# A change to a kernel

A Trainium2 kernel in raw Bass. Each change is traced through the code before it is run; then its result is given, and at the end why.

## The inputs

The reference program's inputs, by name, type and shape:

~~~text
x: float32 [16, 512, 512]
cond_2048: float32 [16, 1024]
mask_BxS_ik0: int32 [16, 512]
mask_BxSx1_fk1: float32 [16, 512, 1]
L0_cond_norm_scale: float32 [512]
L0_cond_norm_bias: float32 [512]
L0_cond_Wq: float32 [512, 512]
L0_cond_bq: float32 [512]
L0_cond_Wk: float32 [512, 512]
L0_cond_bk: float32 [512]
L0_cond_Wv: float32 [512, 512]
L0_cond_bv: float32 [512]
L0_cond_film_emb_W: float32 [1024, 1024]
L0_cond_film_emb_b: float32 [1024]
L0_cond_film_norm_scale: float32 [512]
L0_cond_film_norm_bias: float32 [512]
L0_cond_film_out_W: float32 [512, 512]
L0_cond_film_out_b: float32 [512]
L1_cond_ln_w: float32 [512]
L1_cond_ln_b: float32 [512]
L1_cond_Wq: float32 [512, 512]
L1_cond_bq: float32 [512]
L1_cond_Wk: float32 [512, 512]
L1_cond_bk: float32 [512]
L1_cond_Wv: float32 [512, 512]
L1_cond_bv: float32 [512]
L1_cond_W_emb: float32 [1024, 1024]
L1_cond_b_emb: float32 [1024]
L1_cond_ln2_w: float32 [512]
L1_cond_ln2_b: float32 [512]
L1_cond_W_out: float32 [512, 512]
L1_cond_b_out: float32 [512]
~~~

## The kernel

This version passes the check below. Parts that the changes do not touch are left out, as marked.

~~~python
from contextlib import ExitStack
import concourse.bass as bass
from concourse import mybir
F32, F16, BF16, I32 = mybir.dt.float32, mybir.dt.float16, mybir.dt.bfloat16, mybir.dt.int32
ALU = mybir.AluOpType
ACT = mybir.ActivationFunctionType
AX = mybir.AxisListType
P = 128
B, T, D, E = 16, 512, 512, 1024
NT, NC, NE = T // P, D // P, E // P
HEADS = (16, 8)
EPS = 1e-5
XS = 2048.0
PS = 16384.0
ROOT = 22.63
MASKED = -3.0e38
WK, WQ, WV, WO = range(4)
HI, LO = 0, 1
G, LNB, FS, FB, BK, BE = 0, 4, 8, 12, 16, 20
NV = 28
PRODUCTS = ((HI, HI), (HI, LO), (LO, HI))
PROJ, TR, TAIL = 0, 3, 5
def build(nc, x, cond, mask0, mask1, w, vec, out):
    with ExitStack() as ctx:
        def sb(name, shape, dt):
            return ctx.enter_context(nc.sbuf_tensor(name, shape, dt))
        def sem(name):
            return ctx.enter_context(nc.semaphore(name))
        wsp = [sb(f"wsp{L}", [P, 4, 2, NC, D], F16) for L in range(2)]
# ... lines 30 to 42 left out
        vtmp = sb("vtmp", [P, 2, D], F32)
        z = sb("z", [P, 3, T], F32)
        th = sb("th", [P, 2, T], F32)
        madd = sb("madd", [P, T], F32)
        bc = [sb(f"bc{L}", [P, 3, D], F32) for L in range(2)]
        diag = [sb(f"diag{L}", [P, D], BF16) for L in range(2)]
        ident = sb("ident", [P, P], F32)
        rows = sb("rows", [2 * NV, P], F32)
        cols = sb("cols", [P, 2 * NV], F32)
        embT = sb("embT", [P, NE, B], F32)
        tab = [sb(f"tab{L}", [P, B, 12], F32) for L in range(2)]
        film_t = sb("film_t", [P, 2, NC, B], F32)
        vms = sb("vms", [P, NT], F32)
        ghs = sb("ghs", [P, 8], F32)
        sc = [sb(f"sc{L}", [P, 40], F32) for L in range(2)]
        gs = sb("gs", [P, 4, NC], F32)
        gabs = sb("gabs", [P, NC], F32)
        kam = sb("kam", [P, 2, NC], F32)
        bkp = sb("bkp", [P, 2, NC], F32)
# ... lines 62 to 79 left out
        ps = ctx.enter_context(nc.psum_tensor("ps", [P, 8, 512], F32))
        AM, AR, S, INV = 0, 6, 12, 18
        CK, CQ, CV, CO, EPSY = 24, 25, 26, 27, 28
        TMP = 30
        FILM, VAL = 4, 5
        def raw(m):
            return wsp[1][:, m].rearrange("p a k n -> p (a k n)").bitcast(F32).rearrange("p (k n) -> p k n", k=NC)
        stage = (xr[1][:, :, :], xin[1][:, :, :])
        def wraw(L, m):
            return raw(m) if L == 0 else stage[m % 2]
        def quarter(i):
            return stage[i % 2].rearrange("p t n -> p (t n)").rearrange("p (k n) -> p k n", k=NE)
        s_x, s_rows, s_bc, s_small, s_mask, s_zero = sem("s_x"), sem("s_rows"), sem("s_bc"), sem("s_small"), sem("s_mask"), sem("s_zero")
        s_w0 = [sem(f"s_w0_{m}") for m in range(4)]
        s_stage = [sem("s_stageA"), sem("s_stageB")]
        s_store = [sem(f"s_store{t}") for t in range(NT)]
# ... lines 96 to 101 stand in the diff
        act_xhi, act_kf, act_ke, act_khi, act_qe, act_qhi, act_vhi = (sem(f"act_{n}") for n in ("xhi", "kf", "ke", "khi", "qe", "qhi", "vhi"))
        act_ahi, act_yh, act_z, act_th, act_hhi = (sem(f"act_{n}") for n in ("ahi", "yh", "z", "th", "hhi"))
        dve_xst, dve_xag, dve_xvar, dve_xh, dve_xlo = (sem(f"dve_{n}") for n in ("xst", "xag", "xvar", "xh", "xlo"))
        dve_kmax, dve_ksum, dve_klo, dve_kb, dve_kb1 = (sem(f"dve_{n}") for n in ("kmax", "ksum", "klo", "kb", "kb1"))
        dve_q, dve_qmax, dve_qs, dve_rq, dve_qlo = (sem(f"dve_{n}") for n in ("q", "qmax", "qs", "rq", "qlo"))
        dve_v, dve_vlo, dve_af, dve_alo = (sem(f"dve_{n}") for n in ("v", "vlo", "af", "alo"))
        dve_yst, dve_yag, dve_yvar, dve_ynb = (sem(f"dve_{n}") for n in ("yst", "yag", "yvar", "ynb"))
        dve_h, dve_o = sem("dve_h"), sem("dve_o")
        pool_vm, pool_gh, pool_km, pool_kn, pool_qs, pool_qn, pool_xr, pool_xstd, pool_ystd, pool_madd, pool_hlo = (
            sem(f"pool_{n}") for n in ("vm", "gh", "km", "kn", "qs", "qn", "xr", "xstd", "ystd", "madd", "hlo"))
        def c1(L, j):
            return sc[L][:, j:j + 1]
# ... lines 114 to 119 left out
        def reused(u, n):
            return not (isinstance(u, int) and u < n)
# ... lines 122 to 125 left out
        def _(sp):
            for t in range(NT):
                sp.sem_inc(s_store[t], 16)
            sp.dma_start(xin[0][:, :, :], x_rows[0]).then_inc(s_x, 16)
            for L in range(2):
                r = NV * L
# ... lines 132 to 138 stand in the diff
                    sp.dma_start(vtmp[0:B, 1, :], mask1).then_inc(s_small, 16)
                    sp.dma_start(z[0:B, 0:2, :].rearrange("p a n -> p (a n)"), cond).then_inc(s_small, 16)
                    sp.dma_start(madd[:, :].bitcast(I32), mask0[0:1, :].to_broadcast((P, T))).then_inc(s_mask, 16)
                    for L in range(2):
                        for j, name in enumerate(("bq", "bv", "bo")):
                            sp.dma_start(bc[L][:, j, :], vec[L][name].rearrange("(a n) -> a n", a=1).to_broadcast((P, D))).then_inc(s_bc, 16)
            def load_mask(u, L, b, tests):
                n0 = count(sp, 4 * u)
                n1 = count(sp, tests)
                sp.wait_ge(s_rows, 16 * 12)
                sp.wait_ge(pool_km, n0)
                sp.wait_ge(dve_kb, n1)
                if L == 1:
                    sp.dma_start(madd[:, :], mask1[bass.ds(b, 1), :].to_broadcast((P, T))).then_inc(s_mask, 16)
# ... lines 153 to 161 left out
            def load_stage(j):
                k = j - 2
                if 0 <= k < 4:
                    sp.wait_ge(pe_film, k + 1)
                elif 4 <= k < 8:
                    sp.wait_ge(act_whi, k + 1)
                    sp.wait_ge(dve_wlo, k + 1)
                    if k < 7:
                        sp.wait_ge(pe_bias, k)
                elif k >= 8:
                    sp.wait_ge(pe_film, k - 3)
                if 4 <= j < 8:
                    sp.dma_start(stage[j % 2], w[1][j - 4].rearrange("(k p) n -> p k n", p=P)).then_inc(s_stage[j % 2], 16)
                else:
                    L, q = (0, j) if j < 4 else (1, j - 8)
# ... lines 177 to 182 stand in the diff
                load_stage(j)
            load_mask(2, 1, 0, 2)
            def store(b, u):
                for t in range(NT):
                    n = count(sp, 4 * u + t + 1)
                    sp.wait_ge(s_rows, 16 * 12)
                    sp.wait_ge(dve_o, n)
                    sp.dma_start(out_rows[b][:, t, :], xr[1][:, t, :]).then_inc(s_store[t], 16)
            with sp.Fori(1, B - 1) as i:
# ... lines 192 to 201 left out
        def _(pool):
            def tt(o, a, b, op):
                return nc.gpsimd.tensor_tensor(o, a, b, op)
# ... lines 205 to 222 left out
            def bounds(L, js):
                for j in js:
                    pool.wait_ge(dve_am, 5 * L + j + 1)
                    pool.partition_all_reduce(c1(L, AR + j), c1(L, AM + j), P, bass.bass_isa.ReduceOp.max).then_inc(pool_am, 1)
            def mask_add(u, L):
# ... lines 228 to 230 left out
                if L == 0:
                    pool.tensor_scalar(madd[:, :], madd[:, :].bitcast(I32), 1.0, MASKED, ALU.is_equal, ALU.mult).then_inc(pool_madd, 1)
                else:
                    pool.tensor_scalar(madd[:, :], madd[:, :], 1.0, 1.0e6, ALU.subtract, ALU.mult).then_inc(pool_madd, 1)
            def x_std(u):
                pool.wait_ge(dve_xvar, u + 1)
                tt(xr_std[:, :], xvar[:, :], mhalf[:, :], ALU.pow).then_inc(pool_xstd, 1)
            def prepare(u, L, b):
                x_std(u)
                mask_add(u, L)
            def residual(u, L, b, t):
# ... lines 242 to 250 stand in the diff
                    if c == 0:
                        pool.wait_ge(pool_madd, u + 1)
                    tt(kf[:, c, :], kf[:, c, :], madd[:, :], ALU.add).then_inc(pool_km, 1)
                def key_norm(c):
# ... lines 255 to 258 left out
                    pool.tensor_scalar(kf[:, c, :], kf[:, c, :], rk[:, c:c + 1], PS, ALU.mult, ALU.mult).then_inc(pool_kn, 1)
                def query_shift(t):
                    pool.wait_ge(dve_qmax, 4 * u + t + 1)
                    tt(heads(qf[:, t, :], A[0]), heads(qf[:, t, :], A[0]), per_head(nqmax[:, t], A[0]), ALU.add).then_inc(pool_qs, 1)
                def query_norm(t):
                    pool.wait_ge(dve_rq, 4 * u + t + 1)
                    pool.wait_ge(act_qe, 4 * u + t + 1)
                    tt(heads(qf[:, t, :], A[0]), heads(qf[:, t, :], A[0]), per_head(rq[:, t], A[0]), ALU.mult).then_inc(pool_qn, 1)
                def h_lo(c):
                    pool.wait_ge(act_hhi, 4 * v + c + 1)
                    tt(hT[:, LO, c, :], z[:, c % 3, :], hT[:, HI, c, :], ALU.subtract).then_inc(pool_hlo, 1)
                def y_std(t):
# ... lines 271 to 292 stand in the diff
                    if not late:
                        residual(u, *A, 0)
                        residual(u, *A, 1)
# ... lines 296 to 304 left out
                if A:
                    if N:
                        x_std(u + 1)
                    key_mask(3)
                if Bu:
                    y_std(2)
                if A:
                    if not late:
# ... lines 313 to 318 stand in the diff
                    key_norm(1)
                    query_shift(1)
                    key_norm(2)
# ... lines 322 to 332 left out
                if Bu:
                    h_lo(2)
                    h_lo(3)
# ... lines 336 to 353 stand in the diff
                step(2 * i + 1, (0, i + 1), (1, i - 1), (1, i))
            step(30, (1, 14), (0, 15), None)
            prepare(31, 1, 15)
            step(31, (1, 15), (1, 14), None)
            step(32, None, (1, 15), None)
        @block.scalar
        def _(act):
            def split_weights(L, ms):
                for m in ms:
                    act.wait_ge(dve_scale, 4 * L + m + 1)
                    if L == 1:
                        act.wait_ge(pe_bias, 3)
                        act.wait_ge(dve_wlo, 4)
                    for k in range(NC):
                        last = nc.scalar.activation(wsp[L][:, m, HI, k, :], wraw(L, m)[:, k, :], ACT.Copy, scale=gs[:, m, k:k + 1])
                    last.then_inc(act_whi, 1)
            def prepare(u):
                for j in range(NC):
                    act.wait_ge(pe_xt, 4 * u + j + 1)
# ... lines 373 to 384 stand in the diff
                            act.wait_ge(pe_kt, 4 * u)
                    bias = kbias if A[0] == 0 else bkp[:, 1]
                    nc.scalar.activation(kf[:, c, :], ps[:, PROJ + c % 3, :], ACT.Identity, bias=bias[:, c:c + 1],
                                         scale=c1(A[0], CK)).then_inc(act_kf, 1)
                def key_exp(c):
                    act.wait_ge(dve_kmax, 4 * u + c + 1)
                    nc.scalar.activation(kf[:, c, :], kf[:, c, :], ACT.Exp, bias=nkmax[:, c:c + 1],
                                         accum_out=ksum[:, c:c + 1]).then_inc(act_ke, 1)
                def y_norm(t):
                    act.wait_ge(dve_ynb, 4 * v + t + 1)
                    if t == 0 and reused(u, 2):
                        act.wait_ge(pe_yt, 4 * v)
                    nc.scalar.activation(yh[:, t, :], ps[:, TAIL + (1 + t) % 3, :], ACT.Identity, bias=ynb[:, t:t + 1],
                                         scale=yr_std[:, t:t + 1]).then_inc(act_yh, 1)
# ... lines 399 to 401 left out
                def film_in(c):
# ... lines 403 to 407 left out
                    nc.scalar.activation(z[:, c % 3, :], ps[:, TR + c % 2, :], ACT.Identity, bias=ghs[:, 4 + c:5 + c],
                                         scale=ghs[:, c:c + 1]).then_inc(act_z, 1)
# ... lines 410 to 436 left out
                if Bu:
# ... lines 438 to 440 left out
                    nc.scalar.activation(As[:, HI, :], af[:, :], ACT.Copy).then_inc(act_ahi, 1)
                if A:
                    key_exp(0)
                    keys(1)
                    key_exp(1)
                    keys(2)
                if Bu:
                    y_norm(0)
                if A:
                    key_exp(2)
                    keys(3)
                if Bu:
                    y_norm(1)
# ... lines 454 to 459 stand in the diff
                    query_exp(0)
                    query_exp(1)
                if Bu:
# ... lines 463 to 491 left out
                    h_hi(3)
                if A:
                    v_hi(2)
# ... lines 495 to 515 stand in the diff
                step(2 * i + 1, (0, i + 1), (1, i - 1), (1, i))
            step(30, (1, 14), (0, 15), None)
            prepare(31)
            step(31, (1, 15), (1, 14), None)
            step(32, None, (1, 15), None)
        @block.vector
        def _(dve):
            ts, stt, tt = nc.vector.tensor_scalar, nc.vector.scalar_tensor_tensor, nc.vector.tensor_tensor
            steps = [0]
            def link(ins):
                steps[0] += 1
                ins.then_inc(dve_pro, 1)
                dve.wait_ge(dve_pro, steps[0])
            def power(L, src, j):
                bits = c1(L, TMP).bitcast(I32)
                link(ts(c1(L, TMP), src, 2.0 ** -20, None, ALU.max))
# ... lines 532 to 586 stand in the diff
                link(ins)
                for c in range(NC):
                    ts(tab[L][:, :, 4 + c], film_t[:, 0, c, :], cols[:, c0 + FS + c:c0 + FS + c + 1], 0.5, ALU.mult, ALU.mult)
                    ins = stt(film_t[:, 1, c, :], film_t[:, 0, c, :], cols[:, c0 + FB + c:c0 + FB + c + 1], film_t[:, 1, c, :], ALU.mult, ALU.add)
                link(ins)
                for c in range(NC):
                    ins = ts(tab[L][:, :, 8 + c], film_t[:, 1, c, :], 0.5, None, ALU.mult)
                link(ins)
                a, b = film_t[:, 0, :, :].rearrange("p c b -> p b c"), film_t[:, 1, :, :].rearrange("p c b -> p b c")
                gain, shift = tab[L][:, :, 4:8], tab[L][:, :, 8:12]
                link(stt(a, gain, -1.0, gain, ALU.mult, ALU.max))
                link(stt(b, shift, -1.0, shift, ALU.mult, ALU.max))
                link(ts(film_t[:, 1, :, :], film_t[:, 1, :, :], 2.0, None, ALU.mult))
                link(stt(film_t[:, 0, :, :], film_t[:, 0, :, :], 2.0 * ROOT, film_t[:, 1, :, :], ALU.mult, ALU.add))
                nc.vector.reduce_max(c1(L, AM + FILM), film_t[:, 0, :, :].rearrange("p c b -> p (c b)"), AX.X).then_inc(dve_am, 1)
                dve.wait_ge(pool_am, 5 * L + 5)
                power(L, c1(L, AR + FILM), FILM)
                link(ts(tab[L][:, :, 4:12], tab[L][:, :, 4:12], c1(L, S + FILM), None, ALU.mult))
                tt(c1(L, CO), c1(L, INV + WO), c1(L, INV + FILM), ALU.mult).then_inc(dve_film, 1)
                dve.wait_ge(dve_film, L + 1)
# ... lines 607 to 618 left out
            def x_norm(u, L, t):
                if t == 0:
                    dve.wait_ge(pool_xstd, u + 1)
                    if reused(u, 1):
                        dve.wait_ge(pe_xt, 4 * u)
                ts(xh[:, t, :], xin[L][:, t, :], xmv[:, t, 0:1], xr_std[:, t:t + 1], ALU.subtract, ALU.mult).then_inc(dve_xh, 1)
            def x_lo(u, j):
                dve.wait_ge(act_xhi, 4 * u + j + 1)
                stt(xT[:, LO, j, :], ps[:, TR + j % 2, :], 1.0, xT[:, HI, j, :], ALU.mult, ALU.subtract).then_inc(dve_xlo, 1)
            def all_masked(u, b):
                dve.wait_ge(pool_madd, u + 1)
                nc.vector.reduce_max(nan0[:, 0:1], madd[:, :], AX.X).then_inc(dve_kb1, 1)
                dve.wait_ge(dve_kb1, 2 * b + 1)
# ... lines 632 to 638 stand in the diff
                    if stats:
                        dve.wait_ge(dve_xst, 4 * u + 8)
                    nc.vector.reduce_max(nkmax[:, c:c + 1], kf[:, c, :], AX.X, negate=True).then_inc(dve_kmax, 1)
                def y_stats(t):
                    dve.wait_ge(pe_y, 4 * v + t + 1)
                    nc.vector.bn_stats(ybs[:, t, :], ps[:, TAIL + (1 + t) % 3, :]).then_inc(dve_yst, 1)
# ... lines 645 to 649 left out
                    ts(yvar[:, t:t + 1], ymv[:, t, 1:2], c1(Bu[0], EPSY), None, ALU.add).then_inc(dve_yvar, 1)
# ... lines 651 to 711 left out
                if N:
                    x_stats(u + 1, *N, 2, v)
                    x_stats(u + 1, *N, 3, v)
                if Bu:
                    y_stats(1)
                if A:
                    key_max(2, stats=bool(N))
                if N:
# ... lines 720 to 722 left out
                    y_stats(2)
                if A:
# ... lines 725 to 730 stand in the diff
                    y_stats(3)
                if A:
# ... lines 733 to 766 left out
                    q_lo(1)
                    v_lo(3)
# ... lines 769 to 776 stand in the diff
                    q_lo(2)
                    q_lo(3)
                if Bu:
                    output(1)
                if N:
# ... lines 782 to 785 left out
                if N:
                    if N[0] == 0:
                        all_masked(u + 1, N[1])
                    x_lo(u + 1, 2)
# ... lines 790 to 844 stand in the diff
        def _(pe):
            mm = nc.tensor.matmul
            def prepare(u):
                for j in range(NC):
                    x_transpose(u, j)
            def x_transpose(u, j):
# ... lines 851 to 854 left out
                elif reused(u, 1):
                    pe.wait_ge(dve_qlo, 4 * u - 1 + j)
# ... lines 857 to 864 stand in the diff
                        pe.wait_ge(s_stage[m % 2], 16 * (3 + m // 2))
                    pe.wait_ge(dve_bias, L + 1)
                    W = wraw(L, m)
                    if m == WK:
                        for c in range(NC):
                            for k in range(NC):
                                last = mm(ps[:, TAIL, c:c + 1], W[:, k, P * c:P * c + P], af[:, P * k:P * k + 1],
                                          start=(k == 0), stop=(k == NC - 1))
                    else:
# ... lines 874 to 882 stand in the diff
                        for k in range(NE):
# ... lines 884 to 890 stand in the diff
                    for a, b in PRODUCTS:
                        for k in range(NC):
                            last = mm(ps[:, bank, :], stationary(a, k), moving(b, k), start=(n == 0), stop=(n == 11))
                            n += 1
                    return last
                def keys(c):
                    if c == 0:
                        pe.wait_ge(dve_xlo, 4 * u + 4)
                        pe.wait_ge(dve_wlo, 4 * A[0] + 1)
# ... lines 900 to 904 left out
                    W = wsp[A[0]][:, WK]
                    product(PROJ + c % 3, lambda a, k: W[:, a, k, P * c:P * c + P], lambda b, k: xT[:, b, k, :]).then_inc(pe_k, 1)
                def queries(t):
# ... lines 908 to 913 left out
                    W = wsp[A[0]][:, WQ]
                    product(PROJ + (4 + t) % 3, lambda a, k: xT[:, a, k, P * t:P * t + P], lambda b, k: W[:, b, k, :]).then_inc(pe_q, 1)
                def values(t):
# ... lines 917 to 922 left out
                    W = wsp[A[0]][:, WV]
                    product(PROJ + (8 + t) % 3, lambda a, k: xT[:, a, k, P * t:P * t + P], lambda b, k: W[:, b, k, :]).then_inc(pe_v, 1)
                def attention():
# ... lines 926 to 930 left out
                    for c in range(NC):
                        n = 0
                        for a, b in PRODUCTS:
                            for t in range(NT):
                                last = mm(ps[:, TAIL, P * c:P * c + P], st[:, a, t, P * c:P * c + P], mv[:, b, t, P * c:P * c + P],
# ... lines 936 to 938 left out
                def ys(t):
# ... lines 940 to 947 left out
                    for c in range(NC):
                        for n, (a, b) in enumerate(PRODUCTS):
                            last = mm(ps[:, TAIL + (1 + t) % 3, P * c:P * c + P], qT[:, a, c, P * t:P * t + P], As[:, b, P * c:P * c + P],
                                      start=(n == 0), stop=(n == 2))
                    last.then_inc(pe_y, 1)
                def y_transpose(c):
# ... lines 954 to 960 left out
                    for t in range(NT):
                        last = nc.tensor.transpose(ps[:, TR + c % 2, P * t:P * t + P], yh[:, t, P * c:P * c + P], ident[:, :])
                    last.then_inc(pe_yt, 1)
                def k_transpose(t):
# ... lines 965 to 970 left out
                    for c in range(NC):
                        last = nc.tensor.transpose(ps[:, TR + t % 2, P * c:P * c + P], kf[:, c, P * t:P * t + P], ident[:, :])
                    last.then_inc(pe_kt, 1)
                def q_transpose(c):
# ... lines 975 to 980 left out
                    for t in range(NT):
                        last = nc.tensor.transpose(ps[:, TR + c % 2, P * t:P * t + P], qf[:, t, P * c:P * c + P], ident[:, :])
                    last.then_inc(pe_qt, 1)
                def output(t):
# ... lines 985 to 991 left out
                    W = wsp[Bu[0]][:, WO]
# ... lines 993 to 997 left out
                if A:
                    keys(1)
                if Bu:
                    ys(0)
                if A:
                    keys(2)
                if Bu:
                    ys(1)
                if A:
# ... lines 1007 to 1012 stand in the diff
                    ys(3)
                if A:
# ... lines 1015 to 1024 left out
                if A:
                    values(0)
                    values(1)
                    k_transpose(0)
                    k_transpose(1)
                    values(2)
                    k_transpose(2)
                    k_transpose(3)
# ... lines 1033 to 1040 stand in the diff
                    q_transpose(2)
                    q_transpose(3)
                if Bu:
                    output(1)
                if N:
# ... lines 1046 to 1049 left out
                if N:
                    x_transpose(u + 1, 2)
                    x_transpose(u + 1, 3)
                if Bu:
                    output(3)
# ... lines 1055 to 1081 stand in the diff
                step(2 * i + 1, (0, i + 1), (1, i - 1), (1, i))
            step(30, (1, 14), (0, 15), None)
            prepare(31)
            step(31, (1, 15), (1, 14), None)
            step(32, None, (1, 15), None)
# ... lines 1087 to 1112 left out
~~~

## The check

Each version is built for the chip and then run in the instruction-level simulator with its race detector on. The run must end, and the outputs must be finite and agree with the reference within bounds. A version can fail by a data race, a semaphore race, a deadlock, NaN or inf, wrong values, a read of memory that it has not written, or a refusal by the build. The simulator fills memory that was never written with NaN and refuses most reads of bytes that still belong to an earlier tile.

## Change 1, to the kernel above

~~~diff
--- before.py
+++ after.py
@@ -96,6 +96,7 @@
         pool_const, dve_pro, act_pro, pool_pro, pe_pro = sem("pool_const"), sem("dve_pro"), sem("act_pro"), sem("pool_pro"), sem("pe_pro")
         pe_bias, pe_film, act_whi, dve_wlo, dve_film = sem("pe_bias"), sem("pe_film"), sem("act_whi"), sem("dve_wlo"), sem("dve_film")
         dve_am, pool_am, dve_scale, dve_bias = sem("dve_am"), sem("pool_am"), sem("dve_scale"), sem("dve_bias")
+        dve_keys, dve_emb, dve_fcopy = sem("dve_keys"), sem("dve_emb"), sem("dve_fcopy")
         dve_prep = sem("dve_prep")
         pe_xt, pe_k, pe_q, pe_v, pe_kt, pe_qt = (sem(f"pe_{n}") for n in ("xt", "k", "q", "v", "kt", "qt"))
         pe_at, pe_y, pe_yt, pe_o = (sem(f"pe_{n}") for n in ("at", "y", "yt", "o"))
@@ -132,7 +133,7 @@
                 for name, n in (("g", 4), ("lnb", 4), ("fs", 4), ("fb", 4), ("bk", 4), ("be", 8)):
                     sp.dma_start(rows[r:r + n, :], vec[L][name].rearrange("(r p) -> r p", p=P)).then_inc(s_rows, 16)
                     r += n
-            for m in range(4):
+            for m in (WK, WQ, WV):
                 sp.dma_start(raw(m), w[0][m].rearrange("(k p) n -> p k n", p=P)).then_inc(s_w0[m], 16)
                 if m == 0:
                     sp.dma_start(vtmp[0:B, 0, :].bitcast(I32), mask0).then_inc(s_small, 16)
@@ -177,6 +178,7 @@
                     sp.dma_start(quarter(j), w[L][4].rearrange("(k p) n -> p k n", p=P)[:, :, 256 * q:256 * q + 256]).then_inc(s_stage[j % 2], 16)
             load_stage(0)
             load_stage(1)
+            sp.dma_start(raw(WO), w[0][WO].rearrange("(k p) n -> p k n", p=P)).then_inc(s_w0[WO], 16)
             load_x(1, 0)
             load_mask(1, 0, 1, 1)
             for j in range(2, 12):
@@ -242,9 +244,8 @@
                 if L == 1:
                     pool.wait_ge(s_store[t], 16 * (b + 1))
                 tt(xr[L][:, t, :], xin[L][:, t, :], bc[L][:, 2, :], ALU.add).then_inc(pool_xr, 1)
-            def step(u, A, Bu, N, between=None):
+            def step(u, A, Bu, N, extra={}):
                 late = Bu is not None and A is not None and A[0] == Bu[0]
-                u_is_0 = Bu is None
                 v = u - 1
                 def key_mask(c):
                     pool.wait_ge(act_kf, 4 * u + c + 1)
@@ -271,22 +272,10 @@
                     pool.wait_ge(dve_yvar, 4 * v + t + 1)
                     tt(yr_std[:, t:t + 1], yvar[:, t:t + 1], mhalf[:, 0:1], ALU.pow).then_inc(pool_ystd, 1)
                 if A:
-                    if u_is_0:
-                        pool.wait_ge(dve_prep, 1)
-                        pool.wait_ge(s_bc, 16 * 6)
-                    else:
-                        pool.wait_ge(dve_prep, A[0] + 1)
-                        pool.wait_ge(act_vhi, 4 * u)
-                        pool.wait_ge(dve_vlo, 4 * u)
-                    pool.tensor_copy(vms[:, :], tab[A[0]][:, bass.ds(A[1], 1), 0:4].rearrange("p a c -> p (a c)")).then_inc(pool_vm, 1)
-                if Bu:
-                    pool.wait_ge(dve_film, Bu[0] + 1)
-                    if reused(u, 2):
-                        pool.wait_ge(act_z, 4 * v)
-                    pool.tensor_copy(ghs[:, :], tab[Bu[0]][:, bass.ds(Bu[1], 1), 4:12].rearrange("p a c -> p (a c)")).then_inc(pool_gh, 1)
-                if A:
                     if A[0] == 0:
                         pool.wait_ge(s_x, 16 * (A[1] + 1))
+                    if Bu is None:
+                        pool.wait_ge(s_bc, 16 * 6)
                     if reused(u, 2) and not late:
                         pool.wait_ge(dve_o, 4 * v)
                     key_mask(0)
@@ -313,6 +302,21 @@
                         residual(u, *A, 3)
                 if Bu:
                     y_std(3)
+                if "keys" in extra:
+                    extra["keys"]()
+                if A:
+                    if Bu is None:
+                        pool.wait_ge(dve_prep, 1)
+                    else:
+                        pool.wait_ge(dve_prep, A[0] + 1)
+                        pool.wait_ge(act_vhi, 4 * u)
+                        pool.wait_ge(dve_vlo, 4 * u)
+                    pool.tensor_copy(vms[:, :], tab[A[0]][:, bass.ds(A[1], 1), 0:4].rearrange("p a c -> p (a c)")).then_inc(pool_vm, 1)
+                if Bu:
+                    pool.wait_ge(dve_film, Bu[0] + 1)
+                    if reused(u, 2):
+                        pool.wait_ge(act_z, 4 * v)
+                    pool.tensor_copy(ghs[:, :], tab[Bu[0]][:, bass.ds(Bu[1], 1), 4:12].rearrange("p a c -> p (a c)")).then_inc(pool_gh, 1)
                 if A:
                     query_shift(0)
                     key_norm(0)
@@ -336,18 +340,18 @@
                 if A:
                     if N:
                         mask_add(u + 1, N[0])
-                    if between:
-                        between()
+                    if "values" in extra:
+                        extra["values"]()
                     if late:
                         pool.wait_ge(dve_o, 4 * u)
                         for t in range(NT):
                             residual(u, *A, t)
             prepare(0, 0, 0)
-            bounds(0, (0, 1, 2))
-            step(0, (0, 0), None, None)
-            bounds(0, (3, 4))
+            bounds(0, (WK, WQ, WV))
+            step(0, (0, 0), None, None, {"keys": lambda: bounds(0, (WO,))})
             prepare(1, 0, 1)
-            step(1, (0, 1), (0, 0), None, between=lambda: bounds(1, (0, 1, 2, 3, 4)))
+            step(1, (0, 1), (0, 0), None, {"keys": lambda: bounds(0, (FILM,)),
+                                           "values": lambda: bounds(1, (WK, WQ, WV, WO, FILM))})
             prepare(2, 1, 0)
             with pool.Fori(1, B - 1) as i:
                 step(2 * i, (1, i - 1), (0, i), (0, i + 1))
@@ -373,12 +377,12 @@
                     if j == 0 and reused(u, 1):
                         act.wait_ge(pe_v, 4 * u)
                     nc.scalar.activation(xT[:, HI, j, :], ps[:, TR + j % 2, :], ACT.Copy).then_inc(act_xhi, 1)
-            def step(u, A, Bu, N, between=None):
+            def step(u, A, Bu, N, extra={}):
                 v = u - 1
                 def keys(c):
                     act.wait_ge(pe_k, 4 * u + c + 1)
                     if c == 0:
-                        act.wait_ge(dve_prep, A[0] + 1)
+                        act.wait_ge(dve_keys, A[0] + 1)
                         if A[0] == 0:
                             act.wait_ge(dve_kb, A[1] + 1)
                         if Bu:
@@ -454,6 +458,8 @@
                     y_norm(2)
                 if A:
                     key_exp(3)
+                if "keys" in extra:
+                    extra["keys"]()
                 if Bu:
                     y_norm(3)
                 if A:
@@ -495,21 +501,20 @@
                     q_hi(0)
                     q_hi(1)
                     v_hi(3)
-                    if between:
-                        between()
+                    if "values" in extra:
+                        extra["values"]()
                     q_hi(2)
                     q_hi(3)
                     if N:
                         prepare(u + 1)
-            act.wait_ge(dve_pro, 2)
+            act.wait_ge(s_small, 48)
             nc.scalar.activation(th[0:B, :, :].rearrange("p a n -> p (a n)"), z[0:B, 0:2, :].rearrange("p a n -> p (a n)"),
-                                 ACT.Tanh).then_inc(act_pro, 1)
+                                 ACT.Tanh, scale=0.5).then_inc(act_pro, 1)
             prepare(0)
-            split_weights(0, (WK, WQ, WV))
-            step(0, (0, 0), None, None)
-            split_weights(0, (WO,))
+            split_weights(0, (WK, WQ))
+            step(0, (0, 0), None, None, {"keys": lambda: split_weights(0, (WV, WO))})
             prepare(1)
-            step(1, (0, 1), (0, 0), None, between=lambda: split_weights(1, (WK, WQ, WV, WO)))
+            step(1, (0, 1), (0, 0), None, {"values": lambda: split_weights(1, (WK, WQ, WV, WO))})
             prepare(2)
             with act.Fori(1, B - 1) as i:
                 step(2 * i, (1, i - 1), (0, i), (0, i + 1))
@@ -532,55 +537,63 @@
                 link(ts(bits, bits, 0x7F800000, None, ALU.bitwise_and))
                 link(ts(c1(L, S + j).bitcast(I32), bits, -1.0, float(268 << 23), ALU.mult, ALU.add))
                 link(ts(c1(L, INV + j).bitcast(I32), bits, float(14 << 23), None, ALU.subtract))
-            def split_weights(L, ms):
-                g = cols[:, NV * L + G:NV * L + G + NC]
-                for m in ms:
-                    if L == 0:
-                        dve.wait_ge(s_w0[m], 16)
-                    else:
-                        dve.wait_ge(s_stage[m % 2], 16 * (3 + m // 2))
-                    link(nc.vector.tensor_reduce(kam[:, 0, :], wraw(L, m), AX.X, ALU.max, apply_absolute_value=True))
-                    if m != WO:
-                        link(tt(kam[:, 0, :], kam[:, 0, :], gabs[:, :], ALU.mult))
-                    nc.vector.reduce_max(c1(L, AM + m), kam[:, 0, :], AX.X).then_inc(dve_am, 1)
-                    dve.wait_ge(pool_am, 5 * L + m + 1)
-                    power(L, c1(L, AR + m), m)
-                    if m != WO:
-                        ins = ts(gs[:, m, :], g, c1(L, S + m), None, ALU.mult)
-                    else:
-                        ins = ts(gs[:, m, :], ident[:, 0:NC], 0.0, c1(L, S + m), ALU.mult, ALU.add)
-                    ins.then_inc(dve_scale, 1)
-                    dve.wait_ge(dve_scale, 4 * L + m + 1)
-                    dve.wait_ge(act_whi, 4 * L + m + 1)
-                    for k in range(NC):
-                        ins = stt(wsp[L][:, m, LO, k, :], wraw(L, m)[:, k, :], gs[:, m, k:k + 1], wsp[L][:, m, HI, k, :],
-                                  ALU.mult, ALU.subtract)
-                    ins.then_inc(dve_wlo, 1)
-                    if m == WK:
-                        dve.wait_ge(pe_bias, 3 * L + 1)
-                        link(tt(bkp[:, L, :], ps[:, TAIL, 0:NC], cols[:, NV * L + BK:NV * L + BK + NC], ALU.add))
-                        link(ts(c1(L, CK), c1(L, INV + WK), 1.0 / XS, None, ALU.mult))
-                    elif m == WQ:
-                        dve.wait_ge(pe_bias, 3 * L + 2)
-                        dve.wait_ge(s_bc, 16 * 6)
-                        link(tt(bc[L][:, 0, :], ps[:, TAIL + 1, :], bc[L][:, 0, :], ALU.add))
-                        link(ts(c1(L, CQ), c1(L, INV + WQ), 1.0 / XS, None, ALU.mult))
-                    elif m == WV:
-                        dve.wait_ge(pe_bias, 3 * L + 3)
-                        link(tt(bc[L][:, 1, :], ps[:, TAIL + 2, :], bc[L][:, 1, :], ALU.add))
-                        link(ts(c1(L, CV), c1(L, INV + WV), 1.0 / XS, None, ALU.mult))
-                        link(nc.vector.tensor_reduce(c1(L, TMP + 1), bc[L][:, 1, :], AX.X, ALU.max, apply_absolute_value=True))
-                        link(stt(c1(L, TMP + 1), c1(L, AR + WV), float(D), c1(L, TMP + 1), ALU.mult, ALU.add))
-                        power(L, c1(L, TMP + 1), VAL)
-                        link(ts(c1(L, TMP + 2), c1(L, S + VAL), PS, None, ALU.mult))
-                        link(tt(c1(L, TMP + 2), c1(L, TMP + 2), c1(L, TMP + 2), ALU.mult))
-                        link(ts(c1(L, EPSY), c1(L, TMP + 2), EPS, None, ALU.mult))
-                        link(ts(tab[L][:, :, 0:NT], tab[L][:, :, 0:NT], c1(L, S + VAL), None, ALU.mult))
-                        nc.vector.tensor_copy(c1(L, TMP + 3), c1(L, EPSY)).then_inc(dve_prep, 1)
+            def weight_bound(L, m):
+                if L == 0:
+                    dve.wait_ge(s_w0[m], 16)
+                else:
+                    dve.wait_ge(s_stage[m % 2], 16 * (3 + m // 2))
+                if m > 0:
+                    dve.wait_ge(dve_am, 5 * L + m)
+                link(nc.vector.tensor_reduce(kam[:, 0, :], wraw(L, m), AX.X, ALU.max, apply_absolute_value=True))
+                if m != WO:
+                    link(tt(kam[:, 0, :], kam[:, 0, :], gabs[:, :], ALU.mult))
+                nc.vector.reduce_max(c1(L, AM + m), kam[:, 0, :], AX.X).then_inc(dve_am, 1)
+            def weight_scale(L, m):
+                dve.wait_ge(pool_am, 5 * L + m + 1)
+                power(L, c1(L, AR + m), m)
+                if L == 1:
+                    dve.wait_ge(act_whi, m + 1)
+                    dve.wait_ge(dve_wlo, m + 1)
+                if m != WO:
+                    ins = ts(gs[:, m, :], cols[:, NV * L + G:NV * L + G + NC], c1(L, S + m), None, ALU.mult)
+                else:
+                    ins = ts(gs[:, m, :], ident[:, 0:NC], 0.0, c1(L, S + m), ALU.mult, ALU.add)
+                ins.then_inc(dve_scale, 1)
+            def weight_lo(L, m):
+                dve.wait_ge(dve_scale, 4 * L + m + 1)
+                dve.wait_ge(act_whi, 4 * L + m + 1)
+                for k in range(NC):
+                    ins = stt(wsp[L][:, m, LO, k, :], wraw(L, m)[:, k, :], gs[:, m, k:k + 1], wsp[L][:, m, HI, k, :],
+                              ALU.mult, ALU.subtract)
+                ins.then_inc(dve_wlo, 1)
+            def key_constants(L):
+                dve.wait_ge(pe_bias, 3 * L + 1)
+                link(tt(bkp[:, L, :], ps[:, TAIL, 0:NC], cols[:, NV * L + BK:NV * L + BK + NC], ALU.add))
+                ts(c1(L, CK), c1(L, INV + WK), 1.0 / XS, None, ALU.mult).then_inc(dve_keys, 1)
+            def query_constants(L):
+                dve.wait_ge(pe_bias, 3 * L + 2)
+                dve.wait_ge(s_bc, 16 * 6)
+                link(tt(bc[L][:, 0, :], ps[:, TAIL + 1, :], bc[L][:, 0, :], ALU.add))
+                link(ts(c1(L, CQ), c1(L, INV + WQ), 1.0 / XS, None, ALU.mult))
+            def value_constants(L):
+                dve.wait_ge(pe_bias, 3 * L + 3)
+                link(tt(bc[L][:, 1, :], ps[:, TAIL + 2, :], bc[L][:, 1, :], ALU.add))
+                link(ts(c1(L, CV), c1(L, INV + WV), 1.0 / XS, None, ALU.mult))
+                link(nc.vector.tensor_reduce(c1(L, TMP + 1), bc[L][:, 1, :], AX.X, ALU.max, apply_absolute_value=True))
+                link(stt(c1(L, TMP + 1), c1(L, AR + WV), float(D), c1(L, TMP + 1), ALU.mult, ALU.add))
+                power(L, c1(L, TMP + 1), VAL)
+                link(ts(c1(L, TMP + 2), c1(L, S + VAL), PS, None, ALU.mult))
+                link(tt(c1(L, TMP + 2), c1(L, TMP + 2), c1(L, TMP + 2), ALU.mult))
+                link(ts(c1(L, EPSY), c1(L, TMP + 2), EPS, None, ALU.mult))
+                link(ts(tab[L][:, :, 0:NT], tab[L][:, :, 0:NT], c1(L, S + VAL), None, ALU.mult))
+                nc.vector.tensor_copy(c1(L, TMP + 3), c1(L, EPSY)).then_inc(dve_prep, 1)
+            def film_copy(L):
+                dve.wait_ge(pe_film, 4 * (L + 1))
+                nc.vector.tensor_copy(film_t[:, :, :, :].rearrange("p a c b -> p (a c b)"), ps[:, TAIL, 0:NE * B]).then_inc(dve_fcopy, 1)
             def film(L):
                 c0 = NV * L
-                dve.wait_ge(pe_film, 4 * (L + 1))
-                f = ps[:, TAIL, 0:NE * B].rearrange("p (c b) -> p c b", c=NE)
+                dve.wait_ge(dve_fcopy, L + 1)
+                f = film_t[:, :, :, :].rearrange("p a c b -> p (a c) b")
                 for c in range(NC):
                     nc.vector.tensor_scalar(film_t[:, 0, c, :], f[:, c, :], cols[:, c0 + BE + c:c0 + BE + c + 1], 1.0, ALU.add, ALU.add)
                     ins = ts(film_t[:, 1, c, :], f[:, NC + c, :], cols[:, c0 + BE + NC + c:c0 + BE + NC + c + 1], None, ALU.add)
@@ -632,7 +645,7 @@
                 ts(nan0[:, 1:2], nan0[:, 0:1], 10.0, 0.0, ALU.mult, ALU.mult).then_inc(dve_kb1, 1)
                 dve.wait_ge(dve_kb1, 2 * b + 2)
                 ts(kbias[:, :], bkp[:, 0, :], nan0[:, 1:2], None, ALU.add).then_inc(dve_kb, 1)
-            def step(u, A, Bu, N, between=None):
+            def step(u, A, Bu, N, extra={}):
                 v = u - 1
                 def key_max(c, stats=False):
                     dve.wait_ge(pool_km, 4 * u + c + 1)
@@ -725,6 +738,8 @@
                     key_max(3)
                 if Bu:
                     y_shift(2)
+                if "keys" in extra:
+                    extra["keys"]()
                 if A:
                     query(0)
                 if Bu:
@@ -769,8 +784,8 @@
                 if N:
                     for t in range(NT):
                         x_norm(u + 1, N[0], t)
-                if between:
-                    between()
+                if "values" in extra:
+                    extra["values"]()
                 if Bu:
                     output(0)
                 if A:
@@ -790,55 +805,94 @@
                     x_lo(u + 1, 3)
                 if Bu:
                     output(3)
-            def prepare(u, L, b):
+            def prepare(u, L, b, meanwhile=None):
                 for t in range(NT):
                     x_stats(u, L, b, t, u - 1)
                 dve.wait_ge(dve_xst, 4 * u + 4)
                 x_mean(u)
+                if meanwhile:
+                    meanwhile()
                 for t in range(NT):
                     x_norm(u, L, t)
+            def x_los(u):
                 for j in range(NC):
                     x_lo(u, j)
-            dve.wait_ge(s_small, 48)
-            link(ts(vtmp[0:B, 0, :], vtmp[0:B, 0, :].bitcast(I32), 1.0, -1.0, ALU.is_equal, ALU.mult))
-            zc, tc = z[0:B, 0:2, :].rearrange("p a n -> p (a n)"), th[0:B, :, :].rearrange("p a n -> p (a n)")
-            link(ts(zc, zc, 0.5, None, ALU.mult))
-            link(ts(vtmp[0:B, 0, :], vtmp[0:B, 0, :], 1.0, None, ALU.add))
-            dve.wait_ge(act_pro, 1)
-            link(stt(zc, tc, 1.0, zc, ALU.add, ALU.mult))
-            dve.wait_ge(pe_pro, 1)
-            link(nc.vector.tensor_copy(cols[:, :], ps[:, TR, 0:2 * NV]))
-            dve.wait_ge(pe_pro, 2)
-            link(nc.vector.tensor_copy(embT[:, :, :], ps[:, TR + 1, 0:NE * B].rearrange("p (k b) -> p k b", k=NE)))
-            for L in range(2):
-                c = (NE + NT * L) * B
-                link(nc.vector.tensor_copy(tab[L][:, :, 0:NT], ps[:, TR + 1, c:c + NT * B].rearrange("p (t b) -> p b t", t=NT)))
             def norm_vectors(L):
                 g, b = (cols[:, NV * L + j:NV * L + j + NC] for j in (G, LNB))
                 link(stt(gabs[:, :], g, -1.0, g, ALU.mult, ALU.max))
                 link(nc.vector.tensor_copy(af[:, :].rearrange("p (k n) -> p k n", k=NC),
                                            b.rearrange("p (k n) -> p k n", n=1).to_broadcast((P, NC, P))))
                 nc.vector.tensor_copy(c1(L, TMP + 4), gabs[:, 0:1]).then_inc(dve_bias, 1)
+            def columns():
+                dve.wait_ge(pe_pro, 1)
+                link(nc.vector.tensor_copy(cols[:, :], ps[:, TR, 0:2 * NV]))
+                norm_vectors(0)
+            def condition():
+                dve.wait_ge(s_small, 48)
+                zc, tc = z[0:B, 0:2, :].rearrange("p a n -> p (a n)"), th[0:B, :, :].rearrange("p a n -> p (a n)")
+                dve.wait_ge(act_pro, 1)
+                link(stt(zc, tc, 1.0, zc, ALU.add, ALU.mult))
+                link(ts(vtmp[0:B, 0, :], vtmp[0:B, 0, :].bitcast(I32), 1.0, -1.0, ALU.is_equal, ALU.mult))
+                ts(vtmp[0:B, 0, :], vtmp[0:B, 0, :], 1.0, None, ALU.add).then_inc(dve_emb, 1)
+            def first_layer():
+                dve.wait_ge(pe_pro, 2)
+                e = ps[:, TAIL + 2, 0:NE * B].rearrange("p (k b) -> p k b", k=NE)
+                link(ts(embT[:, :, :], e, 0.5, None, ALU.mult))
+                for L in range(2):
+                    c = (NE + NT * L) * B
+                    ins = nc.vector.tensor_copy(tab[L][:, :, 0:NT], ps[:, TAIL + 2, c:c + NT * B].rearrange("p (t b) -> p b t", t=NT))
+                    if L == 0:
+                        link(ins)
+                ins.then_inc(dve_emb, 1)
+                dve.wait_ge(dve_emb, 2)
+                query_constants(0)
+                weight_lo(0, WV)
+                value_constants(0)
+                weight_bound(0, WO)
+                weight_scale(0, WO)
+                weight_lo(0, WO)
             def second_layer():
                 norm_vectors(1)
-                split_weights(1, (WK, WQ, WV, WO))
+                for m in (WK, WQ, WV, WO):
+                    weight_bound(1, m)
+                    weight_scale(1, m)
+                    weight_lo(1, m)
+                    if m == WK:
+                        key_constants(1)
+                    elif m == WQ:
+                        query_constants(1)
+                    elif m == WV:
+                        value_constants(1)
+                film_copy(1)
                 film(1)
-            norm_vectors(0)
-            prepare(0, 0, 0)
-            split_weights(0, (WK, WQ, WV))
+            prepare(0, 0, 0, meanwhile=columns)
+            weight_bound(0, WK)
+            x_los(0)
+            weight_scale(0, WK)
+            weight_bound(0, WQ)
+            weight_lo(0, WK)
+            weight_scale(0, WQ)
+            key_constants(0)
+            dve.wait_ge(dve_keys, 1)
             all_masked(0, 0)
-            step(0, (0, 0), None, None)
-            split_weights(0, (WO,))
-            film(0)
+            condition()
+            weight_bound(0, WV)
+            weight_lo(0, WQ)
+            weight_scale(0, WV)
+            step(0, (0, 0), None, None, {"keys": first_layer})
             prepare(1, 0, 1)
+            x_los(1)
+            film_copy(0)
             all_masked(1, 1)
-            step(1, (0, 1), (0, 0), None, between=second_layer)
+            step(1, (0, 1), (0, 0), None, {"keys": lambda: film(0), "values": second_layer})
             prepare(2, 1, 0)
+            x_los(2)
             with dve.Fori(1, B - 1) as i:
                 step(2 * i, (1, i - 1), (0, i), (0, i + 1))
                 step(2 * i + 1, (0, i + 1), (1, i - 1), (1, i))
             step(30, (1, 14), (0, 15), None)
             prepare(31, 1, 15)
+            x_los(31)
             step(31, (1, 15), (1, 14), None)
             step(32, None, (1, 15), None)
         @block.tensor
@@ -857,8 +911,8 @@
                 for t in range(NT):
                     last = nc.tensor.transpose(ps[:, TR + j % 2, P * t:P * t + P], xh[:, t, P * j:P * j + P], ident[:, :])
                 last.then_inc(pe_xt, 1)
-            def bias(L):
-                for m in (WK, WQ, WV):
+            def bias(L, ms):
+                for m in ms:
                     if L == 0:
                         pe.wait_ge(s_w0[m], 16)
                     else:
@@ -874,9 +928,9 @@
                         for k in range(NC):
                             last = mm(ps[:, TAIL + m, :], af[:, P * k:P * k + P], W[:, k, :], start=(k == 0), stop=(k == NC - 1))
                     last.then_inc(pe_bias, 1)
-            def film(L):
-                pe.wait_ge(dve_prep, L + 1)
-                for q in range(4):
+            def film(L, quarters):
+                pe.wait_ge(dve_keys, L + 1)
+                for q in quarters:
                     j = q + 8 * L
                     pe.wait_ge(s_stage[j % 2], 16 * (j // 2 + 1))
                     for c in (2 * q, 2 * q + 1):
@@ -884,7 +938,7 @@
                             last = mm(ps[:, TAIL, B * c:B * c + B], quarter(j)[:, k, P * (c % 2):P * (c % 2) + P], embT[:, k, :],
                                       start=(k == 0), stop=(k == NE - 1))
                     last.then_inc(pe_film, 1)
-            def step(u, A, Bu, N, between=None):
+            def step(u, A, Bu, N, extra={}):
                 v = u - 1
                 def product(bank, stationary, moving):
                     n = 0
@@ -1007,6 +1061,8 @@
                     keys(3)
                 if Bu:
                     ys(2)
+                if "keys" in extra:
+                    extra["keys"]()
                 if A:
                     queries(0)
                 if Bu:
@@ -1033,8 +1089,8 @@
                     values(3)
                     q_transpose(0)
                     q_transpose(1)
-                if between:
-                    between()
+                if "values" in extra:
+                    extra["values"]()
                 if Bu:
                     output(0)
                 if A:
@@ -1055,27 +1111,32 @@
             pe.wait_ge(pool_const, 5)
             pe.wait_ge(s_rows, 16 * 12)
             nc.tensor.transpose(ps[:, TR, 0:2 * NV], rows[:, :], ident[0:2 * NV, 0:2 * NV]).then_inc(pe_pro, 1)
-            pe.wait_ge(dve_pro, 4)
-            for k in range(NE):
-                nc.tensor.transpose(ps[:, TR + 1, B * k:B * k + B], z[0:B, k // 4, P * (k % 4):P * (k % 4) + P], ident[0:B, 0:B])
-            for L in range(2):
-                for t in range(NT):
-                    c = (NE + NT * L + t) * B
-                    last = nc.tensor.transpose(ps[:, TR + 1, c:c + B], vtmp[0:B, L, P * t:P * t + P], ident[0:B, 0:B])
-            last.then_inc(pe_pro, 1)
-            pe.wait_ge(dve_pro, 8)
+            pe.wait_ge(dve_bias, 1)
+            bias(0, (WK,))
             prepare(0)
-            bias(0)
-            step(0, (0, 0), None, None)
-            film(0)
-            prepare(1)
-            pe.wait_ge(dve_film, 1)
+            def conditions():
+                pe.wait_ge(dve_emb, 1)
+                for k in range(NE):
+                    nc.tensor.transpose(ps[:, TAIL + 2, B * k:B * k + B], z[0:B, k // 4, P * (k % 4):P * (k % 4) + P], ident[0:B, 0:B])
+                for L in range(2):
+                    for t in range(NT):
+                        c = (NE + NT * L + t) * B
+                        last = nc.tensor.transpose(ps[:, TAIL + 2, c:c + B], vtmp[0:B, L, P * t:P * t + P], ident[0:B, 0:B])
+                last.then_inc(pe_pro, 1)
+                bias(0, (WQ,))
+                pe.wait_ge(dve_emb, 2)
+                bias(0, (WV,))
+                film(0, (0, 1))
             def second_layer():
                 pe.wait_ge(act_yh, 4)
-                bias(1)
-                film(1)
-                pe.wait_ge(dve_film, 2)
-            step(1, (0, 1), (0, 0), None, between=second_layer)
+                bias(1, (WK, WQ, WV))
+                film(1, range(4))
+                pe.wait_ge(dve_fcopy, 2)
+            step(0, (0, 0), None, None, {"keys": conditions})
+            film(0, (2, 3))
+            prepare(1)
+            pe.wait_ge(dve_fcopy, 1)
+            step(1, (0, 1), (0, 0), None, {"values": second_layer})
             prepare(2)
             with pe.Fori(1, B - 1) as i:
                 step(2 * i, (1, i - 1), (0, i), (0, i + 1))
~~~

### Trace

1. The hunks in order.
 - Semaphores: adds `dve_keys`, `dve_emb`, `dve_fcopy`.
 - SP: `raw(WO)` loads after `load_stage(0)` and `load_stage(1)`; its semaphore is still `s_w0[WO]`.
 - Pool: the `vms`/`ghs` copies move behind the key work and `y_std(3)`. `bounds(0,(WO,))` and `bounds(0,(FILM,))` become "keys" extras, and `bounds(1,...)` a "values" extra.
 - ACT: `keys` waits `dve_keys`. Tanh takes `scale=0.5` and waits `s_small`. The splits of WV and WO move into step 0.
 - DVE: `split_weights` is cut into bound, scale, lo and constants. `film_copy` evacuates PSUM into `film_t`, and `film` reads `film_t`. The prologue is reordered.
 - PE: `bias` and `film` take lists. Condition transposes move to bank TAIL+2 (7), inside step 0.

2. Semaphore count on PE `bias`. `pe_bias` reaches 1 from `bias(0,(WK,))`, 2 from WQ, 3 from WV, then 4 to 6 for layer 1. `key_constants(0)` waits 1, `query_constants(0)` 2, `value_constants(0)` 3. The counts agree.

3. Start-up order on DVE: `prepare(0,...)` runs x_stats, x_mean, then `columns`, which waits `pe_pro` 1. PE issues that after `pool_const` 5 and `s_rows`. `norm_vectors(0)` increments `dve_bias` to 1, so PE does WK into bank TAIL=5 columns 0:4 and then `prepare(0)`, whose transposes need `dve_xh`. DVE then does x_norm, `weight_bound(0,WK)` (needs `gabs`, linked), and `x_los(0)`, which needs ACT `act_xhi`. ACT has done Tanh (waits `s_small` 48) and `prepare(0)`. Pool `prepare(0,0,0)` supplies `pool_xstd`, then `bounds` WK, WQ, WV.

4. Does the new position of `raw(WO)` starve SP? `load_stage(0)` and `load_stage(1)` have k=-2 and -1, so no waits apply. `raw` occupies `wsp[1][:, m]`, free of other users then, and `s_w0[WO]` gets 16. `load_stage(2)` waits `pe_film` 1, after the WO issue. Nothing blocks.

5. First DVE scales: `weight_scale(0,WK)` waits `pool_am` 1, writes `gs` column WK, `dve_scale` 1. ACT `split_weights(0,(WK,WQ))` waits 1 then 2. `weight_bound(0,WQ)` waits `dve_am` 1, which orders the `kam` rewrite behind the earlier reduce_max. `weight_lo(0,WK)` waits `act_whi` 1. `weight_scale(0,WQ)` waits `pool_am` 2. `key_constants(0)` and the wait on `dve_keys` 1 precede `all_masked`. All advance.
 The same-engine hazard on TMP: `power` overwrites TMP after its own linked operations, and links order it.

6. `condition` waits `act_pro` 1. The old code halved `z` on DVE before Tanh; now Tanh reads z with scale 0.5, and z becomes (tanh+1)*z = 2·silu, halved by `ts(embT, e, 0.5)`. The value agrees: 0.5·z·(1+tanh(z/2)). The scaled mask `vtmp` row 0 is linked before its second ts; the `dve_emb` increment sits on the last ts, and z's write was linked before. `vtmp[:,1,:]` comes by DMA, covered by `s_small` 48 through `dve_emb`.

7. ACT in step 0: keys(0) waits `pe_k` 1 and `dve_keys` 1. On PE, keys wait `dve_wlo` ≥1 and `dve_xlo` 4. Key work continues to key_exp(3), then "keys" does the WV and WO splits, waiting `dve_scale` 3 and 4. DVE had issued `weight_scale(0,WV)` before step 0, needing `pool_am` 3; Pool runs that bound before step 0. Then WO: DVE `first_layer` issues `weight_bound(0,WO)` after `value_constants(0)`, which needs `pe_bias` 3.
 Pool "keys" runs `bounds(0,(WO,))` after key work and residuals, then waits `dve_prep` 1. The prep comes from `value_constants`, ahead of WO. No cycle here.

8. PE in "keys": waits `dve_emb` 1, transposes into bank 7, then `bias(0,(WQ,))` writes TAIL+1=6, waits `dve_emb` 2, then `bias(0,(WV,))` writes TAIL+2=7 after DVE's reads. DVE `first_layer` waits `pe_pro` 2, copies, second tab copy carries `dve_emb`; the first is linked. Column extents: (8+4+4)·16=256 of 512. Good.
 Bank 5 next: `film(0,(0,1))` writes TAIL bank 5 columns 0:64. `key_constants(0)` read bank 5 before `dve_keys` 1, and `film` waits `dve_keys` 1. It also reads `embT`, which `dve_emb` 2 covers transitively. `quarter(0)`, `quarter(1)` use `s_stage` 16.

9. Does anything in step 0 overwrite bank 5 between film quarters 0,1 and 2,3? Step 0's attention writes `ps[:, TAIL, ...]`. Is attention for u run in step u or step u+1? The `af` conversion to `As` on ACT (the `act_ahi` copy), preceding keys(1), and `ys` stand under `if Bu`, so attention is under `Bu` with v. The Bu parts are skipped in step 0. So bank 5 keeps quarters until `film(0,(2,3))` after step 0.
 `film_copy(0)` waits `pe_film` 4, reads 128 columns, `dve_fcopy` 1. PE waits that before step 1, whose attention writes bank 5. Good.

10. Does `af`, the bias operand, survive? In layer 0, bias WQ and WV read `af` in step 0; attention's write of `af` is under Bu, in step 1. `norm_vectors(1)` rewrites `af` in step 1 at "values", after As was formed (the DVE passed y stats, dependent on As). Layer-0 bias reads ended by `pe_bias` 3, waited. Good.

11. The stage buffers: `load_stage(2)` needs `pe_film` 1; 3 needs 2. PE `film(0,(2,3))` then waits `s_stage` 32, which j=2,3 give. `load_stage(4)` waits `pe_film` 3 for A. In step 0, does SP block before `load_stage(2)`? `load_x(1,0)` and `load_mask(1,0,1,1)` precede: the mask waits `pool_km` 4, from step 0 keys, and `dve_kb` 1, from `all_masked(0, 0)` before step 0, while `load_x` waits on left-out lines. PE `film(0,(0,1))` needs only stages 0,1. No cycle.
 But stage aliases `xr[1]` and `xin[1]`: layer-1 data arrives after `load_stage` 11, unchanged.

12. `raw(WO)` and layer 1: ACT `split_weights(1)` writes `wsp[1]` over raw after `pe_bias` 3 and `dve_wlo` 4. DVE `weight_scale(1,m)` now waits `act_whi ≥ m+1` and `dve_wlo ≥ m+1`, covering the rewrite of `gs[:,m]`.

13. `film_t` layout: film_copy writes (a c b) with a·c = 8 chunks, all 128 columns. `film(0)` does `film_t[:,0,c] = f[:,c]+...` and `film_t[:,1,c] = f[:,NC+c]+...`, in place, exact overlaps. `dve_fcopy` L+1 is waited. Good.

14. Step 1: DVE "keys" runs `film(0)`: it waits `pool_am` 5, from Pool "keys" `bounds(0,(FILM,))` after `y_std(3)`. `y_std(3)` waits `dve_yvar`, 4 tokens, from `y_stats(3)`.
 In DVE order, y_stats(3) is printed just before `if A:` after the "keys" extra and `query(0)` (new lines: y_shift(2), extra, query(0), if Bu: y_stats(3)). Hence `film(0)` blocks DVE on `pool_am` ≥ 5, while Pool's `y_std(3)`, before its "keys" extra, needs `dve_yvar` ≥ 4·v+3+1 = 4, which DVE issues only after `film(0)`.

15. Is that `dve_yvar` possibly issued earlier? Each `y_stats` increments once by `ts(yvar[:, t:t+1], ...)`, and `y_stats(3)` needs `pe_y` 4. Printed DVE order has `y_stats(3)` as the line following hunk `query(0)` / `if Bu:`, the only route to statistic 3. 16. Could another engine supply the fifth `pool_am`? Increments come only from `bounds`: 3 before step 0, the fourth for WO in step 0, the fifth for FILM behind `y_std(3)` on Pool's in-order stream. `yvar` for t=3 reads statistics that `y_stats(3)` makes, so its increment lies behind `film(0)` in the DVE stream. The cycle is: DVE in `film(0)` waits for Pool's FILM bound; Pool in `y_std(3)` waits for DVE's fourth `dve_yvar`. No timing changes it.

17. Step 0 escapes because its Bu is None and `y_std` is skipped. In step 1, PE `ys(3)` itself is not blocked, yet its result is never read. The remaining hunks ("values" extras, `film(1)`) lie beyond this point; Pool's `bounds(1,...)` there has no preceding wait of the same shape in the printed lines.

18. The prologue's reordering, bank 5 and 7 reuse, `film_t` and `gs` all close on printed waits. The fault met first is the crossed placement of the "keys" extra, before `y_stats(3)` on DVE and after `y_std(3)` on Pool, certain on every schedule. The forecast is a hang in step 1.

Verdict before the run: it deadlocks (chance of passing: 4 in 100).

### Result

The version deadlocked.

~~~text
DeadlockException: Deadlock detected!
simulate(): machine quiescent with 53 timeline(s) still parked — deadlock:
  core 0 I-103: parked on SemWait { wait: SyncWait { sync_type: semaphore, id: 123, ant_name: Some("act_whi"), wait_mode: sem_ge_imm, wait_value: Some(5), wait_reg: None }, receive_overhead_ns: 0 }
  core 0 I-1934: parked on SemWait { wait: SyncWait { sync_type: semaphore, id: 127, ant_name: Some("pool_am"), wait_mode: sem_ge_imm, wait_value: Some(5), wait_reg: None }, receive_overhead_ns: 7 }
  core 0 I-3597: parked on SemWait { wait: SyncWait { sync_type: semaphore, id: 152, ant_name: Some("act_yh"), wait_mode: sem_ge_imm, wait_value: Some(4), wait_reg: None }, receive_overhead_ns: 29 }
[cut]
~~~

## Trying a fix

Step 14 of the trace found this. `pool_am` at 5 is the Vector engine's wait in `film(0)`. The `act_yh` wait for 4 (PE `y_transpose(0)` of step 1) and the `act_whi` wait for 5 (SP `load_stage(6)`) are consequences. Pool's "keys" extra must precede `y_std(3)`.

~~~diff
--- before.py
+++ after.py
@@ -301,8 +301,8 @@
                     if not late:
                         residual(u, *A, 3)
-                if Bu:
-                    y_std(3)
                 if "keys" in extra:
                     extra["keys"]()
+                if Bu:
+                    y_std(3)
                 if A:
                     if Bu is None:
~~~

Pool now answers the FILM bound before it needs the fourth `dve_yvar`, so the Vector engine can leave `film(0)` and issue `y_stats(3)`. `y_std(2)` still comes earlier, for `y_shift(2)`. Step 0 skips `y_std` and keeps its order. No count changes. The remaining risk is a fault that the hang hid, in the split second layer or the loop with its later `vms` and `ghs` copies; the printed waits there close. Chance of passing: 84 in 100.

The patched version passed the check.

The run confirms that the swap on Pool breaks the cycle and no second fault shows; the patched version was not run on a chip. It cures the fault. `y_std(3)` now queues behind the FILM bound in step 1 only. The cause's "must precede" is too strong: a callback for step 1 alone, placed on DVE behind the fourth `dve_yvar` increment, would break the cycle too. Moving the shared "keys" point there would not do: in step 0, PE's `conditions` waits for `dve_emb` 2 from `first_layer` ahead of `queries(0)`, so `first_layer` must stay ahead of DVE's `query(0)`. That `query(0)` waits for the product of `queries(0)` is likely but stands in left-out lines. That `y_std(2)` serves `y_shift(2)`, and that the waits close, rested on left-out lines.

## Why change 1 failed

Each engine's stream runs in order, so a wait holds back everything behind it, and two streams whose waits cross can never finish.

Before the change, `film(0)` on DVE and `bounds(0, (3, 4))` on Pool both stood between steps 0 and 1, with no `y` statistic of step 1 ahead of either.

A chip would hang too (not run): the Trainium skill's "Debugging Trainium Hangs" page names unsatisfiable semaphore waits as a cause.

The trace in hindsight. Step 14 decided it, with step 16 counting the `pool_am` increments. Recounted, these hold.

Step 15 rested on left-out lines: some stand between the printed head of `y_stats` and `ts(yvar[:, t:t+1], ...)`. Step 11's remark that layer-1 data arrives after the last stage load, step 9's that attention stands under `Bu`, and step 10's account of when attention writes `af`, also rested on left-out lines. So step 18's statement that all of these close on printed waits claims more than the printed code shows.

The message confirms the DVE wait of step 14. Pool's half is not in the printed part of the message; it follows from the code. The pass of the patched version bears out steps 2 to 13 as far as the simulator goes, though no run tested their hunks alone.

To carry over. When a callback is inserted at one named point in several engines' streams, and one engine's callback waits on another's, look at every wait that stands ahead of the callback on the supplying engine. None of them may need, directly or through other engines, something that the waiting engine issues only after its own wait.
